# A change to a kernel

A Trainium2 kernel in raw Bass. Each change is traced through the code before it is run; then its result is given, and at the end why.

## The inputs

From the reference program:

~~~python
kernel_name = 'mk_conv_attn_hybrid_d2_conv_nhwc256_r4_432037'
~~~

The reference program's inputs, by name, type and shape:

~~~text
x: float32 [4, 16, 16, 64]
L0_conv_offset_w: float32 [3, 3, 64, 27]
L0_conv_offset_b: float32 [1, 1, 1, 27]
L0_conv_dcn_weight: float32 [64, 64, 3, 3]
L1_attn_w_qkv: float32 [768, 64]
L1_attn_w_out: float32 [64, 256]
L1_attn_b_out: float32 [64]
L1_attn_w1: float32 [256, 64]
L1_attn_wv: float32 [256, 64]
L1_attn_w2: float32 [64, 256]
L1_attn_ln1_g: float32 [64]
L1_attn_ln1_b: float32 [64]
L1_attn_ln2_g: float32 [64]
L1_attn_ln2_b: float32 [64]
L1_ffn_U_i: float32 [64, 64]
L1_ffn_V_i: float32 [64, 64]
L1_ffn_b_i: float32 [64]
L1_ffn_U_f: float32 [64, 64]
L1_ffn_V_f: float32 [64, 64]
L1_ffn_b_f: float32 [64]
L1_ffn_U_c: float32 [64, 64]
L1_ffn_V_c: float32 [64, 64]
L1_ffn_b_c: float32 [64]
L1_ffn_U_o: float32 [64, 64]
L1_ffn_V_o: float32 [64, 64]
L1_ffn_b_o: float32 [64]
~~~

## The kernel

This version passes the check below. Parts that the changes do not touch are left out, as marked.

~~~python
from contextlib import ExitStack
import numpy as np
import concourse.bass as bass
from concourse import mybir
F32 = mybir.dt.float32
BF16 = mybir.dt.bfloat16
ALU = mybir.AluOpType
ACT = mybir.ActivationFunctionType
AX = mybir.AxisListType
P = 128
B, SIDE, C = 4, 16, 64
N = SIDE * SIDE
TAPS = 9
OFFS = 3 * TAPS
OFFS2 = 2 * OFFS
ZC = TAPS * C // 2
HALVES = N // P
NHEADS, HD = 8, 32
HG = NHEADS * HD // P
HPG = NHEADS // HG
DFF = 256
FT = DFF // P
TT = 32
NT = N // TT
STEPS = TT
HC = C // 2
RING = 2 * STEPS
HATS_AT = 3
BATCH = 3
TOKENS_AT = (4, 7, 10)
CHANNELS_AT = (5, 8, 11)
KEYS_AT = (4, 7, 10)
VALUES_AT = (6, 9)
SLOTS = 2 * BATCH
TURNS = 3
UNIT_RING = 4
FIRST = -9
EXP_SHIFT = 20.0
HEADS = (11, 19)
FIRST_TILE_FROM = 18
PROJECT = 18
SUMMED = 21
WIDEN = 20
GELU = 20
PROJECTED = 19
GATED = 22
PRODUCT = 23
NARROW = 24
NARROWED = 26
STATS = (21, 26, 28)
AGGR = (22, 26, 29)
CENTRED = (24, 27)
SCALED = (25, 28, 30)
CELL_INPUT = 30
CELL_READY = 31
LEAD = 32
OUT_LAG = 2
GN_EPS = LN_EPS = 1e-5
COLS_LOAD = 4608
COLS_GROUPS = 4096
NS_STEP = 780
NS_FILL = 54
MOST = 3 * 512
COLS_EARLY = 512
NS_SCORES, NS_TURN, NS_WEIGH, NS_QUERIES = 570, 300, 320, 580
NS_PROJECT, NS_WIDEN, NS_NARROW, NS_INPUT, NS_PRELOAD, NS_STATES = 430, 545, 420, 140, 600, 210
K_ID, K_PAIR = 0, P
K_BASE = K_PAIR + P
K_GRID = K_BASE + HALVES * TAPS * 2
K_MASK = K_GRID + SIDE
K_END = K_MASK
CW_OW, CW_OB = 0, TAPS * OFFS2
CW_END = CW_OB + 1
AW_QKV, AW_OUT, AW_W1, AW_WV = 0, 768, 768 + HG * C, 768 + HG * C + DFF
AW_W2 = AW_WV + DFF
AW_BO = AW_W2 + FT * C
AW_END = AW_BO + 1
LW_V, LW_U, LW_END = 0, 3 * C, 6 * C
VEC_BO, VEC_G1, VEC_B1, VEC_G2, VEC_B2 = range(5)
def hybrid_kernel(nc, x_fm2, x_fm, conv_w, dcn_w, attn_w, lstm_w, vecs, consts, out):
    ctx = ExitStack()
    with ctx:
        def sb(name, shape, dt=F32):
            return ctx.enter_context(nc.sbuf_tensor(name, shape, dt))
        def bank(name):
            return ctx.enter_context(nc.psum_tensor(name, [P, 512], F32))
        def sem(name):
            return ctx.enter_context(nc.semaphore(name))
        X2 = sb("X2", [P, 2, N])
        X = sb("X", [C, B, N])
        CW = sb("CW", [P, CW_END])
        DW = sb("DW", [P, 2, TAPS * C])
        AW = sb("AW", [P, AW_END])
        LW = sb("LW", [C + 1, LW_END])
        VEC = sb("VEC", [P, 5, C])
        K = sb("K", [P, K_END])
# ... lines 97 to 99 left out
        grid = K[:, K_GRID:K_GRID + SIDE]
        OW = CW[:, CW_OW:CW_OB].rearrange("p (t o) -> p t o", t=TAPS)
        OB = CW[0:OFFS2, CW_OB:CW_OB + 1]
        gstat = sb("gstat", [P, 2, 6])
        gmv = sb("gmv", [P, 2, 2])
        gsq = sb("gsq", [P, 2, 1])
        gme = sb("gme", [P, 2, 2])
        gvar = sb("gvar", [P, 2, 1])
        grs = sb("grs", [P, 2, 1])
        XN = sb("XN", [P, 2, SIDE + 2, SIDE + 2])
        XC = sb("XC", [P, 2, N])
        OM = sb("OM", [OFFS2, 2, N])
        POS = sb("POS", [P, 2, B, TAPS, HALVES])
        MK = sb("MK", [P, B, TAPS, HALVES])
        HAT = sb("HAT", [P, 2, B, TAPS, HALVES, SIDE])
        A = sb("A", [P, SLOTS, HALVES, N])
        AT = sb("AT", [P, SLOTS, 2, HALVES, P])
        Z = sb("Z", [P, 2, B, TAPS, C])
        T0F = sb("T0F", [C, B, N])
        T0 = sb("T0", [P, NT, C])
        st0 = sb("st0", [P, B, HALVES, 6])
        mv0 = sb("mv0", [P, B, HALVES, 2])
        rs0 = sb("rs0", [P, B, HALVES])
        T0T = sb("T0T", [P, B, HALVES, C])
        YT = sb("YT", [P, B, HALVES, 2, C])
        Y = sb("Y", [P, NT, C])
        YB = sb("YB", [P, NT, C])
        TB = sb("TB", [P, NT, C])
        YF = sb("YF", [P, B, N])
        KF = sb("KF", [P, HG, B, N])
        V = sb("V", [P, B, HALVES, NHEADS * HD])
        QS = sb("QS", [P, HG, B, TT])
        nmax = sb("nmax", [P, UNIT_RING])
        rinv = sb("rinv", [P, UNIT_RING])
        E = sb("E", [P, UNIT_RING, N])
        ET = sb("ET", [P, 2, HALVES, P])
        O = sb("O", [P, HG, TT, B])
        AY = sb("AY", [P, P])
        R1 = sb("R1", [P, C])
        R2 = sb("R2", [P, C])
        X1 = sb("X1", [P, C])
        GE = sb("GE", [P, FT, P])
        FF = sb("FF", [P, FT, P])
        st = sb("st", [P, 3, 6])
        mv = sb("mv", [P, 3, 2])
        rs = sb("rs", [P, 3, 1])
        half_neg = sb("half_neg", [P, NT])
        T1 = sb("T1", [P, NT, C])
        LN3 = sb("LN3", [P, C])
        XT = sb("XT", [C + 1, NT, TT, B])
        VW = sb("VW", [P, 3, C])
        UW = sb("UW", [C + 1, 3, C])
        H = sb("H", [P, RING, B])
        SU = sb("SU", [C, B, 3])
        TO = sb("TO", [C, B])
        OUT = sb("OUT", [P, 2, C])
        FB = sb("FB", [P, 512], BF16)
# ... lines 157 to 161 left out
        b_x, b_y, b_k = banks[3], banks[6], banks[7]
        b_c0, b_c1, b_cs, b_s0, b_s1, b_et, b_pv, b_t = banks
        b_cell = [b_c0, b_c1]
        b_s = [b_s0, b_s1]
        b_s_first = [b_s1, b_c1, b_et]
        b_et_first, b_pv_first, b_pv_last = b_cs, b_c0, b_et
        CS = b_cs[C:P, 0:3 * B].rearrange("p (b q) -> p b q", q=3)
        TC = b_cs[C:P, 3 * B:4 * B]
        GT = b_cs[0:C, 0:3 * B].rearrange("p (b q) -> p b q", q=3)
        ld_x, ld_x1, ld_cw, ld_dw, ld_aw, ld_lw, ld_k, ld_v, zeroed, fb_zero, cs_zero = (sem(n) for n in (
            "ld_x", "ld_x1", "ld_cw", "ld_dw", "ld_aw", "ld_lw", "ld_k", "ld_v", "zeroed", "fb_zero", "cs_zero"))
        v_link = sem("v_link")
        p_link = sem("p_link")
        gn_sent, gn_avg, gn_var, gn_rs, xn_done, xc_done = (sem(n) for n in (
            "gn_sent", "gn_avg", "gn_var", "gn_rs", "xn_done", "xc_done"))
        om_mm, om_low, om_sb, omt_done, mask_act, dist, hat_abs, hat_act = (sem(n) for n in (
# ... lines 178 to 180 left out
        t0_mm, t0_sb, ln0_st, ln0_mv, ln0_rs, y_done, yt_mm, yf_done = (sem(n) for n in (
            "t0_mm", "t0_sb", "ln0_st", "ln0_mv", "ln0_rs", "y_done", "yt_mm", "yf_done"))
        t0_moved, y_moved, e_first = sem("t0_moved"), sem("y_moved"), sem("e_first")
        k_mm, k_sb, v_mm, v_sb, yb_done = (sem(n) for n in ("k_mm", "k_sb", "v_mm", "v_sb", "yb_done"))
        q_mm, q_done, s_mm, s_max, e_done, e_inv, e_norm, et_mm, et_sb, pv_mm, o_done = (sem(n) for n in (
            "q_mm", "q_done", "s_mm", "s_max", "e_done", "e_inv", "e_norm", "et_mm", "et_sb", "pv_mm", "o_done"))
        yf_mm, o_early = sem("yf_mm"), sem("o_early")
        y_mm, r_done, ay_done, h_mm, ge_done, ff_done, ff_mm, t_mv, t_rs, t1_done, ln3_done, xt_mm, xt_done = (
            sem(n) for n in ("y_mm", "r_done", "ay_done", "h_mm", "ge_done", "ff_done", "ff_mm", "t_mv",
                             "t_rs", "t1_done", "ln3_done", "xt_mm", "xt_done"))
        centred, x1_done = sem("centred"), sem("x1_done")
        s_neg, gated = sem("s_neg"), sem("gated")
        st_done = sem("st_done")
        tp_link = sem("tp_link")
        lw_done, ig_mm, o_mm, gates, o_gate, u_done, cell, tanh_c, h_done = (sem(n) for n in (
            "lw_done", "ig_mm", "o_mm", "gates", "o_gate", "u_done", "cell", "tanh_c", "h_done"))
        out_mm, out_add, stored = (sem(n) for n in ("out_mm", "out_add", "stored"))
        block = ctx.enter_context(nc.Block())
        GROUPS = [(b, k) for b in range(B) for k in range(TAPS)]
        UNITS = [(hg, b) for hg in range(HG) for b in range(B)]
        NU = len(UNITS)
        LAST = NT * STEPS
        def start(m):
            return m * STEPS - LEAD
        def at(g):
            return [(m, g - start(m)) for m in range(NT) if (FIRST if m else FIRST_TILE_FROM) <= g - start(m) < LEAD]
        def leaving(g):
            m, o = divmod(g - OUT_LAG, STEPS)
            return m - 1 if o == 0 and 1 <= m <= NT else None
        SCORES_AT = [-3] + [2 * u - 1 for u in range(1, NU)]
        EXP_AT = [2 * u for u in range(NU)]
        SUM_AT = [2 * u + 1 for u in range(NU)]
        TURN_AT = [2 * u + 2 for u in range(NU)]
        TURNED_AT = [2 * u + 3 for u in range(NU)]
        WEIGH_AT = [2 * u + 4 for u in range(NU)]
        def queries_at(m):
            return -6 if m == 1 else -9
        EVERY = range(start(0) + FIRST_TILE_FROM, LAST + OUT_LAG + 2)
        def unit(m, u):
            return UNITS[u] if m else (u % HG, u // HG)
        def score_bank(m, u):
            return b_s[u % 2] if m else b_s_first[u % 3]
        def sum_of(m, u):
            return score_bank(m, u)[:, N:N + 1]
        def normalised_on_pool(n):
            return n if n <= NU - 2 else max(NU, n) - 2
        def queries_ready(m):
            return B + m
        def gate_out(m, gate, rows, cols):
            half, place = ((0, 0), (0, P), (C, 0))[gate]
            return b_cell[m % 2][half + rows.start:half + rows.stop, place + cols.start:place + cols.stop]
        @block.sync
        def _(sp):
            sp.dma_start(X2[:], x_fm2).then_inc(ld_x, 16)
            sp.dma_start(CW[:], conv_w).then_inc(ld_cw, 16)
            sp.dma_start(DW[:], dcn_w).then_inc(ld_dw, 16)
            sp.dma_start(AW[:], attn_w).then_inc(ld_aw, 16)
            sp.dma_start(VEC[:], vecs.rearrange("(o v) c -> o v c", o=1).to_broadcast([P, 5, C])).then_inc(ld_v, 16)
            for b in range(B):
                sp.wait_ge(t0_sb, b + 1)
                for q in range(P // TT):
                    sp.dma_start(T0[b:P:B, q::P // TT, :], T0T[TT * q:TT * (q + 1), b, :, :]).then_inc(t0_moved, 16)
                sp.wait_ge(y_done, b + 1)
                for q in range(P // TT):
                    sp.dma_start(Y[b:P:B, q::P // TT, :], YT[TT * q:TT * (q + 1), b, :, 0, :]).then_inc(y_moved, 16)
            for m in range(NT):
                sp.wait_ge(out_add, m + 1)
                if m >= 1:
                    sp.wait_ge(stored, 16 * m)
                sp.dma_start(out[m], OUT[:, m % 2, :]).then_inc(stored, 16)
            sp.wait_ge(stored, NT * 16)
        @block.gpsimd
        def _(pool):
            def link(ins, n=[0]):
                n[0] += 1
                ins.then_inc(p_link, 1)
                pool.wait_ge(p_link, n[0])
            nc.gpsimd.memset(XN[:], 0.0).then_inc(zeroed, 1)
            nc.gpsimd.memset(half_neg[:], -0.5).then_inc(zeroed, 1)
            nc.gpsimd.memset(H[:], 0.0).then_inc(zeroed, 1)
            nc.gpsimd.memset(VW[:], 0.0).then_inc(zeroed, 1)
            nc.gpsimd.memset(XT[:], 1.0).then_inc(zeroed, 1)
            nc.gpsimd.memset(SU[:], 1.0).then_inc(zeroed, 1)
            nc.gpsimd.memset(AY[:], 0.0).then_inc(zeroed, 1)
            pool.wait_ge(gn_var, 1)
            link(nc.gpsimd.tensor_scalar(gvar[:], gvar[:], GN_EPS, None, ALU.add))
            nc.gpsimd.tensor_tensor(grs[:, :, 0], gvar[:, :, 0], half_neg[:, 0:2], ALU.pow).then_inc(gn_rs, 1)
            pool.wait_ge(ld_lw, 16)
            for g, s in ((0, 0.5), (1, 1.0), (2, 0.5)):
                nc.gpsimd.tensor_scalar(VW[0:C, g, :], LW[0:C, LW_V + C * g:LW_V + C * (g + 1)], 0.5 * s, None,
                                        ALU.mult).then_inc(lw_done, 1)
                nc.gpsimd.tensor_scalar(UW[:, g, :], LW[:, LW_U + C * g:LW_U + C * (g + 1)], s, None,
                                        ALU.mult).then_inc(lw_done, 1)
            def first_root(b):
                pool.wait_ge(ln0_mv, b + 1)
                link(nc.gpsimd.tensor_scalar(rs0[:, b, :], mv0[:, b, :, 1], LN_EPS, None, ALU.add))
                nc.gpsimd.tensor_tensor(rs0[:, b, :], rs0[:, b, :], half_neg[:, 0:HALVES], ALU.pow).then_inc(ln0_rs, 1)
            def residuals():
                pool.wait_ge(ld_v, 16)
                pool.wait_ge(y_moved, 16 * B * P // TT)
                nc.gpsimd.tensor_tensor(YB[:], Y[:], VEC[:, VEC_BO:VEC_BO + 1, :].to_broadcast([P, NT, C]),
                                        ALU.add).then_inc(yb_done, 1)
                pool.wait_ge(t0_moved, 16 * B * P // TT)
                nc.gpsimd.tensor_tensor(TB[:], T0[:], VEC[:, VEC_B2:VEC_B2 + 1, :].to_broadcast([P, NT, C]),
                                        ALU.add).then_inc(yb_done, 1)
            def inverse_root(m, j):
                i = 3 * m + j + 1
                pool.wait_ge(t_mv, i)
                nc.gpsimd.tensor_scalar(rs[:, j, :], mv[:, j, 1:2], LN_EPS, None, ALU.add).then_inc(tp_link, 1)
                pool.wait_ge(tp_link, i)
                nc.gpsimd.tensor_tensor(rs[:, j, :], rs[:, j, :], half_neg[:, 0:1], ALU.pow).then_inc(t_rs, 1)
            def normalised(m, u):
                i = NU * m + u
                pool.wait_ge(e_inv, i + 1)
                r = i % UNIT_RING
                nc.gpsimd.tensor_scalar(E[:, r, :], E[:, r, :], rinv[:, r:r + 1], 1.0, ALU.mult, ALU.mult
                                        ).then_inc(e_norm, 1)
            for b in range(B):
                first_root(b)
            for u in range(NU - 2):
                normalised(0, u)
            residuals()
            for g in EVERY:
                for m, o in at(g):
                    if m > 0 and o in SUM_AT:
                        normalised(m, SUM_AT.index(o))
                    if o in AGGR:
                        inverse_root(m, AGGR.index(o))
        @block.tensor
        def _(pe):
            def fill(cols, idle):
                while cols >= 128:
                    n = min(cols, 512)
                    nc.tensor.matmul(idle[:, 0:n], FB[:, 0:P], FB[:, 0:n], start=True, stop=True)
                    cols -= n
# ... lines 316 to 382 left out
            def channels(b):
                pe.wait_ge(y_done, b + 1)
                for h in range(HALVES):
                    mm = nc.tensor.transpose(b_x[:, P * h:P * (h + 1)], YT[:, b, h, :, :].rearrange("p d c -> p (d c)"),
                                             ident)
                mm.then_inc(yt_mm, 1)
            def keys_queries(b):
                pe.wait_ge(ld_aw, 16)
                pe.wait_ge(yf_done, b + 1)
                if b == 0:
                    pe.wait_ge(z_sb, 4 * B)
                else:
                    pe.wait_ge(v_sb, 2 * b)
                for hg in range(HG):
                    r = slice(C * hg, C * (hg + 1))
                    nc.tensor.matmul((b_y, b_k)[hg][:, 0:N], AW[r, AW_QKV + 256 + P * hg:AW_QKV + 256 + P * (hg + 1)],
                                     YF[r, b, :], start=True, stop=True).then_inc(k_mm, 1)
                for hg in range(HG):
                    if b == B - 1:
                        mm = nc.tensor.matmul(b_x[:, TT * hg:TT * (hg + 1)], AW[0:C, AW_QKV + P * hg:AW_QKV + P * (hg + 1)],
                                              YF[0:C, b, 0:TT], start=True, stop=True)
                    else:
                        r = slice(C * hg, C * (hg + 1))
                        mm = nc.tensor.matmul((b_y, b_k)[hg][:, N:N + TT], AW[r, AW_QKV + P * hg:AW_QKV + P * (hg + 1)],
                                              YF[r, b, 0:TT], start=True, stop=True)
                mm.then_inc(q_mm, 1)
            def values(b):
                pe.wait_ge(k_sb, 2 * (b + 1))
                pe.wait_ge(q_done, b + 1)
                for h in range(HALVES):
                    r = slice(C * h, C * (h + 1))
                    mm = nc.tensor.matmul((b_y, b_k)[h][:, 0:256], YF[r, b, P * h:P * (h + 1)],
                                          AW[r, AW_QKV + 512:AW_QKV + 768], start=True, stop=True)
                mm.then_inc(v_mm, 1)
# ... lines 417 to 423 left out
            def scores(m, u):
                hg, b = unit(m, u)
                i = NU * m + u
                if m == 0:
                    pe.wait_ge(k_sb, 2 * (b + 1))
                    pe.wait_ge(q_done, b + 1)
                elif u == 0:
                    pe.wait_ge(q_done, queries_ready(m))
                if i == 0:
                    pe.wait_ge(t0f_done, 2 * (B - 1))
                elif i == 1:
                    pe.wait_ge(at_sb, len(GROUPS))
                elif i == 2:
                    pe.wait_ge(t0f_done, 2 * B)
                elif m == 0:
                    pe.wait_ge(e_inv, i - 2)
                else:
                    pe.wait_ge(e_inv, i - 1)
                for h in range(HPG):
                    r = slice(HD * h, HD * (h + 1))
                    mm = nc.tensor.matmul(score_bank(m, u)[r, 0:N], QS[r, hg, b, :], KF[r, hg, b, :], start=True, stop=True)
                mm.then_inc(s_mm, 1)
            def turn_probs(m, u):
                i = NU * m + u
                if m >= 1 and u == 0:
                    pe.wait_ge(q_done, queries_ready(m))
                elif i >= 1:
                    pe.wait_ge(et_sb, i)
                if m == 0 and u >= NU - 2:
                    pe.wait_ge(e_first, u - (NU - 2) + 1)
                else:
                    pe.wait_ge(e_norm, normalised_on_pool(i + 1))
                for h in range(HALVES):
                    mm = nc.tensor.transpose((b_et if m else b_et_first)[:, P * h:P * (h + 1)],
                                             E[:, i % UNIT_RING, P * h:P * (h + 1)], ident)
                mm.then_inc(et_mm, 1)
            def weigh(m, u):
                hg, b = unit(m, u)
                i = NU * m + u
                pe.wait_ge(et_sb, i + 1)
                if m == 0:
                    pe.wait_ge(v_sb, 2 * (b + 1))
                if u == 0 and m >= 1:
                    pe.wait_ge(ff_done, m)
                if u == B and m >= 1:
                    pe.wait_ge(o_done, HG * m + 1)
                dst = b_pv if m else b_pv_last if b == B - 1 else b_pv_first
                if m == 0 and u == NU - HG:
                    pe.wait_ge(e_inv, NU - HG)
                for half in range(HALVES):
                    for h in range(HPG):
                        r = slice(HD * h, HD * (h + 1))
                        c = slice(P * hg + HD * h, P * hg + HD * (h + 1))
                        mm = nc.tensor.matmul(dst[r, P * hg + TT * b:P * hg + TT * (b + 1)],
                                              V[:, b, half, c], ET[:, i % 2, half, TT * h:TT * (h + 1)],
                                              start=(half == 0), stop=(half == HALVES - 1), skip_group_check=True)
                mm.then_inc(pv_mm, 1)
# ... lines 481 to 500 left out
            scores(0, 1)
            values(2)
            scores(0, 2)
            channels(3)
            keys_queries(3)
            turn_probs(0, 0)
            scores(0, 3)
            turn_probs(0, 1)
            weigh(0, 0)
            values(3)
            scores(0, 4)
            turn_probs(0, 2)
            weigh(0, 1)
            for u in range(5, NU):
                scores(0, u)
                turn_probs(0, u - 2)
                weigh(0, u - 3)
            for u in (NU - 2, NU - 1):
                turn_probs(0, u)
                weigh(0, u - 1)
            weigh(0, NU - 1)
            def project_turned(m, hg):
                pe.wait_ge(o_done, HG * m + hg + 1)
                if m == 0:
                    pe.wait_ge(o_early, HG)
# ... lines 526 to 548 left out
            def narrow(m):
                pe.wait_ge(ff_done, m + 1)
                for j in range(FT):
                    mm = nc.tensor.matmul(b_t[:, 0:C], FF[:, j, :], AW[:, AW_W2 + C * j:AW_W2 + C * (j + 1)],
                                          start=(j == 0), stop=(j == FT - 1))
                mm.then_inc(ff_mm, 1)
            def turn_input(m):
                pe.wait_ge(ln3_done, m + 1)
                nc.tensor.transpose(b_t[0:C, 0:P], LN3[:], ident).then_inc(xt_mm, 1)
            def turn_states(m):
                pe.wait_ge(h_done, STEPS * (m + 1))
                pe.wait_ge(xt_done, min(m + 2, NT))
                r = slice(STEPS * (m % 2), STEPS * (m % 2) + STEPS)
                nc.tensor.transpose(b_t[:, 0:C], H[0:C, r, :].rearrange("p s b -> p (s b)"), ident[0:C, 0:C]
                                    ).then_inc(out_mm, 1)
            def preload(m):
                pe.wait_ge(xt_done, m + 1)
                if m >= 2:
                    pe.wait_ge(gates, STEPS * (m - 1))
                    pe.wait_ge(o_gate, STEPS * (m - 1))
                else:
                    pe.wait_ge(lw_done, 6)
                    pe.wait_ge(zeroed, 7)
                for gate in range(3):
                    nc.tensor.matmul(gate_out(m, gate, slice(0, C), slice(0, P)), UW[:, gate, :],
                                     XT[:, m, :, :].rearrange("p s b -> p (s b)"), start=(gate != 1), stop=True,
                                     skip_group_check=True)
            def planned(g):
                ns = 0
                for m, o in at(g):
                    ns += NS_QUERIES * (o == queries_at(m)) + NS_SCORES * (o in SCORES_AT) + NS_WEIGH * (o in WEIGH_AT)
                    ns += NS_TURN * (o in TURN_AT) + NS_PROJECT * (o in (PROJECT, PROJECT + 1)) + NS_PROJECT // 2 * (o == PROJECT + 2)
                    ns += NS_WIDEN * (o in (WIDEN, WIDEN + 1)) + NS_NARROW * (o == NARROW)
                    ns += NS_INPUT * (o == CELL_INPUT) + NS_PRELOAD * (o == CELL_READY)
                return ns + NS_STATES * (leaving(g) is not None)
            def beside(g):
                for m, o in at(g):
                    if o == CELL_INPUT:
                        turn_input(m)
                    if o == CELL_READY:
                        preload(m)
                    if o == queries_at(m):
                        queries(m)
                    if m > 0 and o in SCORES_AT:
                        scores(m, SCORES_AT.index(o))
                    if m > 0 and o in WEIGH_AT:
                        weigh(m, WEIGH_AT.index(o))
                    if m > 0 and o in TURN_AT:
                        turn_probs(m, TURN_AT.index(o))
                    if o == PROJECT:
                        project_turned(m, 0)
                        (project_turned if m == 0 else project)(m, 1 if m == 0 else 0)
                    if o == PROJECT + 1:
                        (project if m == 0 else project_turned)(m, 0 if m == 0 else 1)
                    if o == PROJECT + 2:
                        project(m, 1)
                    if o == WIDEN:
                        widen(m, 0)
                    if o == WIDEN + 1:
                        widen(m, 1)
                    if o == NARROW:
                        narrow(m)
                if leaving(g) is not None:
                    turn_states(leaving(g))
            def gate_sums(m, s, gate):
                for r in (slice(0, HC), slice(HC, C)):
                    mm = nc.tensor.matmul(gate_out(m, gate, r, slice(B * s, B * (s + 1))), VW[0:C, gate, r],
                                          H[0:C, (STEPS * m + s - 1) % RING, :], start=False, stop=True,
                                          skip_group_check=True)
                return mm
            for g in EVERY:
                if 0 <= g < LAST:
                    m, s = divmod(g, STEPS)
                    if g >= 1:
                        pe.wait_ge(h_done, g)
                    gate_sums(m, s, 0)
                    gate_sums(m, s, 1).then_inc(ig_mm, 1)
                    idle = b_cell[(m + 1) % 2]
                    cols = min(P * ((NS_STEP - planned(g)) // NS_FILL), MOST)
                    if g == LAST - 1:
                        cols = 0
                    gate_sums(m, s, 2).then_inc(o_mm, 1)
                    fill(cols, idle)
                elif start(0) + PROJECT <= g < start(0) + CELL_READY and not start(0) + PROJECT <= g <= start(0) + PROJECT + 2:
                    fill(COLS_EARLY if g < start(0) + NARROWED else MOST, b_cell[1])
                beside(g)
        @block.scalar
        def _(act):
# ... lines 637 to 645 left out
            def z_out(i):
                b, pt = divmod(i, 2)
                for m in range(2):
                    act.wait_ge(z_mm, 2 * i + m + 1)
                    nc.scalar.copy(Z[:, pt, b, :, :].rearrange("p k f -> p (k f)")[:, ZC * m:ZC * (m + 1)],
                                   b_z[2 * (i % 3) + m][:, 0:ZC]).then_inc(z_sb, 1)
# ... lines 652 to 661 left out
            def hats_abs(b):
                v = HAT[:, :, b, :, :, :].rearrange("p d k h v -> p d (k h v)")
                act.wait_ge(dist, b + 1)
                nc.scalar.activation(v, v, ACT.Abs).then_inc(hat_abs, 1)
            def hats_relu(b):
                v = HAT[:, :, b, :, :, :].rearrange("p d k h v -> p d (k h v)")
                act.wait_ge(hat_abs, b + 1)
                nc.scalar.activation(v, v, ACT.Relu, bias=1.0, scale=-1.0).then_inc(hat_act, 1)
# ... lines 670 to 675 left out
            def tokens_out(b):
                act.wait_ge(t0_mm, b + 1)
                act.wait_ge(ln0_st, b + 1)
                nc.scalar.copy(T0T[:, b, :, :].rearrange("p h c -> p (h c)"), b_x[:, 0:P]).then_inc(t0_sb, 1)
            def channels_out(b):
                act.wait_ge(yt_mm, b + 1)
                nc.scalar.copy(YF[:, b, :], b_x[:, 0:N]).then_inc(yf_done, 1)
            def keys_out(b):
                for hg in range(HG if b < B - 1 else 1):
                    act.wait_ge(k_mm, 2 * b + hg + 1)
                    if hg == 0 and b < B - 1:
                        act.wait_ge(q_done, b + 1)
                    nc.scalar.copy(KF[:, hg, b, :], (b_y, b_k)[hg][:, 0:N]).then_inc(k_sb, 1)
            def values_out(b):
                act.wait_ge(v_mm, b + 1)
                for h in range(HALVES if b < B - 2 else 1):
                    nc.scalar.copy(V[:, b, h, :], (b_y, b_k)[h][:, 0:256]).then_inc(v_sb, 1)
            def exponents(m, u):
                i = NU * m + u
                act.wait_ge(s_max, i + 1)
                if i >= UNIT_RING:
                    act.wait_ge(et_mm, i - UNIT_RING + 1)
                r = i % UNIT_RING
                nc.scalar.activation(E[:, r, :], score_bank(m, u)[:, 0:N], ACT.Sigmoid, bias=nmax[:, r:r + 1],
                                     accum_out=sum_of(m, u)).then_inc(e_done, 1)
            def turned(m, u):
                i = NU * m + u
                act.wait_ge(et_mm, i + 1)
                if i >= 2:
                    act.wait_ge(pv_mm, i - 1)
                nc.scalar.copy(ET[:, i % 2, :, :].rearrange("p h q -> p (h q)"), (b_et if m else b_et_first)[:, 0:N]
                               ).then_inc(et_sb, 1)
            for g, (b, k) in enumerate(GROUPS):
                if k == HATS_AT and b + 1 < B:
# ... lines 710 to 737 left out
            exponents(0, 3)
            values_out(3)
            turned(0, 2)
            for u in range(4, NU):
                exponents(0, u)
                turned(0, u - 1)
            turned(0, NU - 1)
            def queries_out(m):
                act.wait_ge(q_mm, B + m)
                act.wait_ge(s_mm, NU * m)
                nc.scalar.mul(QS[:].rearrange("p g b t -> p (g b t)"), b_et[:, 0:2 * P], HD ** -0.5).then_inc(q_done, 1)
            def gelu(m):
                act.wait_ge(h_mm, 2 * m + 1)
                ge = GE[:].rearrange("p j q -> p (j q)")
                nc.scalar.activation(ge, b_t[:, 0:FT * P], ACT.Erf, scale=2 ** -0.5).then_inc(ge_done, 1)
# ... lines 753 to 779 left out
        def _(dve):
            def link(ins, n=[0]):
                n[0] += 1
                ins.then_inc(v_link, 1)
                dve.wait_ge(v_link, n[0])
            nc.vector.memset(FB[:], 0.0).then_inc(fb_zero, 1)
            dve.wait_ge(ld_x, 16)
            for j in range(2):
                ins = nc.vector.bn_stats(gstat[:, j, :], X2[:, j, :])
            link(ins)
            for j in range(2):
                ins = nc.vector.bn_aggr(gmv[:, j, :], gstat[:, j, :])
# ... lines 792 to 830 left out
            def masked(b):
                dve.wait_ge(hat_act, b + 1)
                v = HAT[:, 0, b, :, :, :].rearrange("p k h v -> p (k h) v")
                m = MK[:, b, :, :].rearrange("p k h -> p (k h)")
                link(nc.vector.tensor_tensor(v, v, m[:, :, None].to_broadcast([P, TAPS * HALVES, SIDE]), ALU.mult))
            def sampled(b):
                dve.wait_ge(cv_mm, TAPS * (b + 1))
                if b == 0:
                    dve.wait_ge(ld_x1, 16)
                low, high = (b_cv[b % 2][C * i:C * (i + 1), 0:N] for i in range(2))
                nc.vector.tensor_tensor(T0F[:, b, :], low, X[:, b, :], ALU.add).then_inc(t0f_done, 1)
                dve.wait_ge(t0f_done, 2 * b + 1)
                nc.vector.tensor_tensor(T0F[:, b, :], high, T0F[:, b, :], ALU.add).then_inc(t0f_done, 1)
            def token_stats(b):
                dve.wait_ge(t0_mm, b + 1)
                for h in range(HALVES):
                    ins = nc.vector.bn_stats(st0[:, b, h, :], b_x[:, C * h:C * (h + 1)])
                ins.then_inc(ln0_st, 1)
                dve.wait_ge(ln0_st, b + 1)
                for h in range(HALVES):
                    ins = nc.vector.bn_aggr(mv0[:, b, h, :], st0[:, b, h, :])
                ins.then_inc(ln0_mv, 1)
            def token_norm(b):
                dve.wait_ge(ln0_rs, b + 1)
                dve.wait_ge(t0_sb, b + 1)
                for h in range(HALVES):
                    ins = nc.vector.tensor_scalar(YT[:, b, h, :, :], T0T[:, b, h, None, :].to_broadcast([P, 2, C]),
                                                  mv0[:, b, h, 0:1], rs0[:, b, h:h + 1], ALU.subtract, ALU.mult)
                ins.then_inc(y_done, 1)
            def first_queries(b):
                dve.wait_ge(q_mm, b + 1)
                if b == B - 1:
                    ins = nc.vector.tensor_scalar(QS[:, :, b, :], b_x[:, 0:HG * TT].rearrange("p (g t) -> p g t", g=HG),
                                                  HD ** -0.5, None, ALU.mult)
                else:
                    for hg in range(HG):
                        ins = nc.vector.tensor_scalar(QS[:, hg, b, :], (b_y, b_k)[hg][:, N:N + TT], HD ** -0.5, None,
                                                      ALU.mult)
                ins.then_inc(q_done, 1)
            def last_keys():
                dve.wait_ge(k_mm, 2 * B)
                nc.vector.tensor_copy(KF[:, 1, B - 1, :], b_k[:, 0:N]).then_inc(k_sb, 1)
            def second_values(b):
                dve.wait_ge(v_mm, b + 1)
                nc.vector.tensor_copy(V[:, b, 1, :], b_k[:, 0:256]).then_inc(v_sb, 1)
# ... lines 876 to 894 left out
            def normalised(u):
                dve.wait_ge(e_inv, u + 1)
                r = u % UNIT_RING
                nc.vector.tensor_scalar(E[:, r, :], E[:, r, :], rinv[:, r:r + 1], None, ALU.mult).then_inc(e_first, 1)
# ... lines 899 to 920 left out
            def heads_early(hg):
                dve.wait_ge(pv_mm, NU - HG)
                nc.vector.tensor_copy(O[:, hg, :, 0:B - 1].rearrange("p t b -> p b t"),
                                      b_pv_first[:, P * hg:P * hg + TT * (B - 1)].rearrange("p (b t) -> p b t", b=B - 1)
                                      ).then_inc(o_early, 1)
            def heads_last(hg):
                dve.wait_ge(pv_mm, NU)
                nc.vector.tensor_copy(O[:, hg, :, B - 1], b_pv_last[:, P * hg + TT * (B - 1):P * (hg + 1)]).then_inc(o_done, 1)
            token_norm(2)
            sampled(3)
            first_queries(2)
# ... lines 932 to 956 left out
            normalised(7)
            for hg in range(HG):
                heads_early(hg)
            for hg in range(HG):
                heads_last(hg)
            def heads_out(m, hg):
                dve.wait_ge(pv_mm, NU * m + B * (hg + 1))
                dve.wait_ge(y_mm, m)
                nc.vector.tensor_copy(O[:, hg, :, :].rearrange("p t b -> p b t"),
                                      b_pv[:, P * hg:P * (hg + 1)].rearrange("p (b t) -> p b t", b=B)).then_inc(o_done, 1)
            def norm_stats(m, j, src):
                nc.vector.bn_stats(st[:, j, :], src).then_inc(st_done, 1)
            def norm_aggr(m, j):
                dve.wait_ge(st_done, 3 * m + j + 1)
                nc.vector.bn_aggr(mv[:, j, :], st[:, j, :]).then_inc(t_mv, 1)
            def norm_apply(m, j, dst, src):
                dve.wait_ge(t_rs, 3 * m + j + 1)
                return nc.vector.tensor_scalar(dst, src, mv[:, j, 0:1], rs[:, j, :], ALU.subtract, ALU.mult)
            def centre(m, j, r, gain):
                dve.wait_ge(t_mv, 3 * m + j + 1)
                nc.vector.scalar_tensor_tensor(out=r, in0=r, scalar=mv[:, j, 0:1], in1=VEC[:, gain, :],
                                               op0=ALU.subtract, op1=ALU.mult).then_inc(centred, 1)
            def scale(m, j, dst, r, bias):
                dve.wait_ge(centred, 2 * m + j + 1)
                dve.wait_ge(t_rs, 3 * m + j + 1)
                return nc.vector.scalar_tensor_tensor(out=dst, in0=r, scalar=rs[:, j, :], in1=bias,
                                                      op0=ALU.mult, op1=ALU.add)
            def beside_gates(g):
                for m, o in at(g):
# ... lines 986 to 992 left out
                        heads_out(m, HEADS.index(o))
                    if o == SUMMED:
                        dve.wait_ge(y_mm, m + 1)
                        if m == 0:
                            dve.wait_ge(yb_done, 1)
                        nc.vector.tensor_tensor(R1[:], b_et[:, 0:C], YB[:, m, :], ALU.add).then_inc(r_done, 1)
                    if m == 0 and o == AGGR[0]:
                        norm_aggr(m, 0)
# ... lines 1001 to 1022 left out
                    if o == CENTRED[1]:
                        centre(m, 1, R2[:], VEC_G2)
                    if o == SCALED[1]:
                        if m == 0:
                            dve.wait_ge(yb_done, 2)
                        scale(m, 1, T1[:, m, :], R2[:], TB[:, m, :]).then_inc(t1_done, 1)
                    if o == AGGR[2]:
                        norm_aggr(m, 2)
# ... lines 1031 to 1132 left out
def kernel(**inputs):
# ... lines 1134 to 1137 left out
    args = [nc.dram_tensor(f"in_{n}", a.shape, F32, kind="ExternalInput").ap() for n, a in arrays.items()]
    out = nc.dram_tensor("out_0_dram", (NT, P, C), F32, kind="ExternalOutput").ap()
# ... lines 1140 to 1144 left out
~~~

## The check

Each version is built for the chip and then run in the instruction-level simulator with its race detector on. The run must end, and the outputs must be finite and agree with the reference within bounds. A version can fail by a data race, a semaphore race, a deadlock, NaN or inf, wrong values, a read of memory that it has not written, or a refusal by the build. The simulator fills memory that was never written with NaN and refuses most reads of bytes that still belong to an earlier tile. The race detector takes semaphore waits and drains, with what follows from them, as order. Queue order serves between TensorE's matmuls and transposes, except in the row-tile case below; on another engine it does not order a compute instruction's write after an earlier compute instruction's read, whatever the distance. It also counts as data races, when nothing orders them, two engines on one PSUM bank and 32-partition quadrant, reads included; two matmuls from different row tiles of one tiling mode into one bank and quadrant; and two Pool instructions in which different Q7 cores both read or both write the same 16 partitions, the cores being counted from each operand's start partition. A wait on an engine's compute instruction covers its earlier compute instructions. Most reads of SBUF or PSUM bytes last written under another tensor's name are refused, padding included.

## Change 1, to the kernel above

~~~diff
--- before.py
+++ after.py
@@ -33,11 +33,13 @@
 VALUES_AT = (6, 9)
 SLOTS = 2 * BATCH
 TURNS = 3
+SOON = 2
 UNIT_RING = 4
 FIRST = -9
 EXP_SHIFT = 20.0
 HEADS = (11, 19)
 FIRST_TILE_FROM = 18
+RESIDUALS = 16
 PROJECT = 18
 SUMMED = 21
 WIDEN = 20
@@ -100,7 +102,7 @@
         grid = K[:, K_GRID:K_GRID + SIDE]
         OW = CW[:, CW_OW:CW_OB].rearrange("p (t o) -> p t o", t=TAPS)
         OB = CW[0:OFFS2, CW_OB:CW_OB + 1]
-        gstat = sb("gstat", [P, 2, 6])
+        gstat = sb("gstat", [P, 2, 9])
         gmv = sb("gmv", [P, 2, 2])
         gsq = sb("gsq", [P, 2, 1])
         gme = sb("gme", [P, 2, 2])
@@ -117,7 +119,7 @@
         Z = sb("Z", [P, 2, B, TAPS, C])
         T0F = sb("T0F", [C, B, N])
         T0 = sb("T0", [P, NT, C])
-        st0 = sb("st0", [P, B, HALVES, 6])
+        st0 = sb("st0", [P, B, HALVES, 9])
         mv0 = sb("mv0", [P, B, HALVES, 2])
         rs0 = sb("rs0", [P, B, HALVES])
         T0T = sb("T0T", [P, B, HALVES, C])
@@ -140,7 +142,7 @@
         X1 = sb("X1", [P, C])
         GE = sb("GE", [P, FT, P])
         FF = sb("FF", [P, FT, P])
-        st = sb("st", [P, 3, 6])
+        st = sb("st", [P, 3, 9])
         mv = sb("mv", [P, 3, 2])
         rs = sb("rs", [P, 3, 1])
         half_neg = sb("half_neg", [P, NT])
@@ -163,15 +165,15 @@
         b_c0, b_c1, b_cs, b_s0, b_s1, b_et, b_pv, b_t = banks
         b_cell = [b_c0, b_c1]
         b_s = [b_s0, b_s1]
-        b_s_first = [b_s1, b_c1, b_et]
+        b_s_first = [b_s1, b_c1, b_et, b_s1, b_c1, b_s0, b_pv, b_t]
         b_et_first, b_pv_first, b_pv_last = b_cs, b_c0, b_et
         CS = b_cs[C:P, 0:3 * B].rearrange("p (b q) -> p b q", q=3)
         TC = b_cs[C:P, 3 * B:4 * B]
         GT = b_cs[0:C, 0:3 * B].rearrange("p (b q) -> p b q", q=3)
         ld_x, ld_x1, ld_cw, ld_dw, ld_aw, ld_lw, ld_k, ld_v, zeroed, fb_zero, cs_zero = (sem(n) for n in (
             "ld_x", "ld_x1", "ld_cw", "ld_dw", "ld_aw", "ld_lw", "ld_k", "ld_v", "zeroed", "fb_zero", "cs_zero"))
+        eps_set = sem("eps_set")
         v_link = sem("v_link")
-        p_link = sem("p_link")
         gn_sent, gn_avg, gn_var, gn_rs, xn_done, xc_done = (sem(n) for n in (
             "gn_sent", "gn_avg", "gn_var", "gn_rs", "xn_done", "xc_done"))
         om_mm, om_low, om_sb, omt_done, mask_act, dist, hat_abs, hat_act = (sem(n) for n in (
@@ -191,7 +193,6 @@
         centred, x1_done = sem("centred"), sem("x1_done")
         s_neg, gated = sem("s_neg"), sem("gated")
         st_done = sem("st_done")
-        tp_link = sem("tp_link")
         lw_done, ig_mm, o_mm, gates, o_gate, u_done, cell, tanh_c, h_done = (sem(n) for n in (
             "lw_done", "ig_mm", "o_mm", "gates", "o_gate", "u_done", "cell", "tanh_c", "h_done"))
         out_mm, out_add, stored = (sem(n) for n in ("out_mm", "out_add", "stored"))
@@ -219,7 +220,9 @@
         def unit(m, u):
             return UNITS[u] if m else (u % HG, u // HG)
         def score_bank(m, u):
-            return b_s[u % 2] if m else b_s_first[u % 3]
+            return b_s[u % 2] if m else b_s_first[u]
+        def turned_bank(m, u):
+            return b_et[:, 0:N] if m else b_et_first[:, N * (u % 2):N * (u % 2 + 1)]
         def sum_of(m, u):
             return score_bank(m, u)[:, N:N + 1]
         def normalised_on_pool(n):
@@ -251,10 +254,6 @@
             sp.wait_ge(stored, NT * 16)
         @block.gpsimd
         def _(pool):
-            def link(ins, n=[0]):
-                n[0] += 1
-                ins.then_inc(p_link, 1)
-                pool.wait_ge(p_link, n[0])
             nc.gpsimd.memset(XN[:], 0.0).then_inc(zeroed, 1)
             nc.gpsimd.memset(half_neg[:], -0.5).then_inc(zeroed, 1)
             nc.gpsimd.memset(H[:], 0.0).then_inc(zeroed, 1)
@@ -262,8 +261,8 @@
             nc.gpsimd.memset(XT[:], 1.0).then_inc(zeroed, 1)
             nc.gpsimd.memset(SU[:], 1.0).then_inc(zeroed, 1)
             nc.gpsimd.memset(AY[:], 0.0).then_inc(zeroed, 1)
+            pool.wait_ge(zeroed, 7)
             pool.wait_ge(gn_var, 1)
-            link(nc.gpsimd.tensor_scalar(gvar[:], gvar[:], GN_EPS, None, ALU.add))
             nc.gpsimd.tensor_tensor(grs[:, :, 0], gvar[:, :, 0], half_neg[:, 0:2], ALU.pow).then_inc(gn_rs, 1)
             pool.wait_ge(ld_lw, 16)
             for g, s in ((0, 0.5), (1, 1.0), (2, 0.5)):
@@ -273,22 +272,19 @@
                                         ALU.mult).then_inc(lw_done, 1)
             def first_root(b):
                 pool.wait_ge(ln0_mv, b + 1)
-                link(nc.gpsimd.tensor_scalar(rs0[:, b, :], mv0[:, b, :, 1], LN_EPS, None, ALU.add))
-                nc.gpsimd.tensor_tensor(rs0[:, b, :], rs0[:, b, :], half_neg[:, 0:HALVES], ALU.pow).then_inc(ln0_rs, 1)
-            def residuals():
-                pool.wait_ge(ld_v, 16)
-                pool.wait_ge(y_moved, 16 * B * P // TT)
-                nc.gpsimd.tensor_tensor(YB[:], Y[:], VEC[:, VEC_BO:VEC_BO + 1, :].to_broadcast([P, NT, C]),
-                                        ALU.add).then_inc(yb_done, 1)
-                pool.wait_ge(t0_moved, 16 * B * P // TT)
-                nc.gpsimd.tensor_tensor(TB[:], T0[:], VEC[:, VEC_B2:VEC_B2 + 1, :].to_broadcast([P, NT, C]),
-                                        ALU.add).then_inc(yb_done, 1)
+                nc.gpsimd.tensor_tensor(rs0[:, b, :], mv0[:, b, :, 1], half_neg[:, 0:HALVES], ALU.pow).then_inc(ln0_rs, 1)
+            def residuals(m):
+                if m == 0:
+                    pool.wait_ge(ld_v, 16)
+                    pool.wait_ge(y_moved, 16 * B * P // TT)
+                nc.gpsimd.tensor_tensor(YB[:, m, :], Y[:, m, :], VEC[:, VEC_BO, :], ALU.add).then_inc(yb_done, 1)
+                if m == 0:
+                    pool.wait_ge(t0_moved, 16 * B * P // TT)
+                nc.gpsimd.tensor_tensor(TB[:, m, :], T0[:, m, :], VEC[:, VEC_B2, :], ALU.add).then_inc(yb_done, 1)
             def inverse_root(m, j):
                 i = 3 * m + j + 1
                 pool.wait_ge(t_mv, i)
-                nc.gpsimd.tensor_scalar(rs[:, j, :], mv[:, j, 1:2], LN_EPS, None, ALU.add).then_inc(tp_link, 1)
-                pool.wait_ge(tp_link, i)
-                nc.gpsimd.tensor_tensor(rs[:, j, :], rs[:, j, :], half_neg[:, 0:1], ALU.pow).then_inc(t_rs, 1)
+                nc.gpsimd.tensor_tensor(rs[:, j, :], mv[:, j, 1:2], half_neg[:, 0:1], ALU.pow).then_inc(t_rs, 1)
             def normalised(m, u):
                 i = NU * m + u
                 pool.wait_ge(e_inv, i + 1)
@@ -299,9 +295,11 @@
                 first_root(b)
             for u in range(NU - 2):
                 normalised(0, u)
-            residuals()
+            residuals(0)
             for g in EVERY:
                 for m, o in at(g):
+                    if m > 0 and o == RESIDUALS:
+                        residuals(m)
                     if m > 0 and o in SUM_AT:
                         normalised(m, SUM_AT.index(o))
                     if o in AGGR:
@@ -435,8 +433,10 @@
                     pe.wait_ge(at_sb, len(GROUPS))
                 elif i == 2:
                     pe.wait_ge(t0f_done, 2 * B)
+                elif m == 0 and i <= 4:
+                    pe.wait_ge(e_inv, i - 2)
                 elif m == 0:
-                    pe.wait_ge(e_inv, i - 2)
+                    pe.wait_ge((q_done, v_sb, v_sb)[i - 5], (B, 2 * B, 2 * B)[i - 5])
                 else:
                     pe.wait_ge(e_inv, i - 1)
                 for h in range(HPG):
@@ -447,14 +447,16 @@
                 i = NU * m + u
                 if m >= 1 and u == 0:
                     pe.wait_ge(q_done, queries_ready(m))
-                elif i >= 1:
+                elif m == 0 and i >= 2:
+                    pe.wait_ge(et_sb, i - 1)
+                elif m >= 1:
                     pe.wait_ge(et_sb, i)
                 if m == 0 and u >= NU - 2:
                     pe.wait_ge(e_first, u - (NU - 2) + 1)
                 else:
                     pe.wait_ge(e_norm, normalised_on_pool(i + 1))
                 for h in range(HALVES):
-                    mm = nc.tensor.transpose((b_et if m else b_et_first)[:, P * h:P * (h + 1)],
+                    mm = nc.tensor.transpose(turned_bank(m, u)[:, P * h:P * (h + 1)],
                                              E[:, i % UNIT_RING, P * h:P * (h + 1)], ident)
                 mm.then_inc(et_mm, 1)
             def weigh(m, u):
@@ -501,7 +503,9 @@
             scores(0, 1)
             values(2)
             scores(0, 2)
+            fill(COLS_EARLY, b_pv_first)
             channels(3)
+            fill(COLS_EARLY, b_pv_first)
             keys_queries(3)
             turn_probs(0, 0)
             scores(0, 3)
@@ -511,11 +515,14 @@
             scores(0, 4)
             turn_probs(0, 2)
             weigh(0, 1)
-            for u in range(5, NU):
-                scores(0, u)
-                turn_probs(0, u - 2)
-                weigh(0, u - 3)
-            for u in (NU - 2, NU - 1):
+            scores(0, 5)
+            turn_probs(0, 3)
+            weigh(0, 2)
+            scores(0, 6)
+            scores(0, 7)
+            for u in range(4, NU):
+                if u >= NU - 2:
+                    fill(COLS_EARLY, b_x)
                 turn_probs(0, u)
                 weigh(0, u - 1)
             weigh(0, NU - 1)
@@ -561,6 +568,10 @@
                 r = slice(STEPS * (m % 2), STEPS * (m % 2) + STEPS)
                 nc.tensor.transpose(b_t[:, 0:C], H[0:C, r, :].rearrange("p s b -> p (s b)"), ident[0:C, 0:C]
                                     ).then_inc(out_mm, 1)
+            def preloaded(m, gate, steps, start):
+                return nc.tensor.matmul(gate_out(m, gate, slice(0, C), slice(B * steps.start, B * steps.stop)),
+                                        UW[:, gate, :], XT[:, m, steps, :].rearrange("p s b -> p (s b)"), start=start,
+                                        stop=True, skip_group_check=True)
             def preload(m):
                 pe.wait_ge(xt_done, m + 1)
                 if m >= 2:
@@ -570,9 +581,12 @@
                     pe.wait_ge(lw_done, 6)
                     pe.wait_ge(zeroed, 7)
                 for gate in range(3):
-                    nc.tensor.matmul(gate_out(m, gate, slice(0, C), slice(0, P)), UW[:, gate, :],
-                                     XT[:, m, :, :].rearrange("p s b -> p (s b)"), start=(gate != 1), stop=True,
-                                     skip_group_check=True)
+                    mm = preloaded(m, gate, slice(0, SOON if m == 0 else STEPS), gate != 1)
+                    if m == 0 and gate:
+                        mm.then_inc((ig_mm, o_mm)[gate - 1], 1)
+            def preload_rest():
+                for gate in range(3):
+                    preloaded(0, gate, slice(SOON, STEPS), False)
             def planned(g):
                 ns = 0
                 for m, o in at(g):
@@ -621,16 +635,19 @@
                     m, s = divmod(g, STEPS)
                     if g >= 1:
                         pe.wait_ge(h_done, g)
-                    gate_sums(m, s, 0)
-                    gate_sums(m, s, 1).then_inc(ig_mm, 1)
+                        gate_sums(m, s, 0)
+                        gate_sums(m, s, 1).then_inc(ig_mm, 1)
+                    else:
+                        preload_rest()
                     idle = b_cell[(m + 1) % 2]
                     cols = min(P * ((NS_STEP - planned(g)) // NS_FILL), MOST)
                     if g == LAST - 1:
                         cols = 0
-                    gate_sums(m, s, 2).then_inc(o_mm, 1)
+                    if g >= 1:
+                        gate_sums(m, s, 2).then_inc(o_mm, 1)
                     fill(cols, idle)
-                elif start(0) + PROJECT <= g < start(0) + CELL_READY and not start(0) + PROJECT <= g <= start(0) + PROJECT + 2:
-                    fill(COLS_EARLY if g < start(0) + NARROWED else MOST, b_cell[1])
+                elif start(0) + PROJECT + 2 < g < start(0) + CELL_INPUT:
+                    fill(COLS_EARLY if g < start(0) + NARROWED or g == start(0) + CELL_INPUT - 1 else MOST, b_cell[1])
                 beside(g)
         @block.scalar
         def _(act):
@@ -703,7 +720,7 @@
                 act.wait_ge(et_mm, i + 1)
                 if i >= 2:
                     act.wait_ge(pv_mm, i - 1)
-                nc.scalar.copy(ET[:, i % 2, :, :].rearrange("p h q -> p (h q)"), (b_et if m else b_et_first)[:, 0:N]
+                nc.scalar.copy(ET[:, i % 2, :, :].rearrange("p h q -> p (h q)"), turned_bank(m, u)
                                ).then_inc(et_sb, 1)
             for g, (b, k) in enumerate(GROUPS):
                 if k == HATS_AT and b + 1 < B:
@@ -738,10 +755,12 @@
             exponents(0, 3)
             values_out(3)
             turned(0, 2)
+            exponents(0, 4)
+            turned(0, 3)
+            for u in range(5, NU):
+                exponents(0, u)
             for u in range(4, NU):
-                exponents(0, u)
-                turned(0, u - 1)
-            turned(0, NU - 1)
+                turned(0, u)
             def queries_out(m):
                 act.wait_ge(q_mm, B + m)
                 act.wait_ge(s_mm, NU * m)
@@ -783,9 +802,14 @@
                 ins.then_inc(v_link, 1)
                 dve.wait_ge(v_link, n[0])
             nc.vector.memset(FB[:], 0.0).then_inc(fb_zero, 1)
+            for tile, added in ((gstat[:], N * GN_EPS), (st0[:].rearrange("p b h s -> p (b h) s"), C * LN_EPS),
+                                (st[:], C * LN_EPS)):
+                nc.vector.memset(tile[:, :, 6:8], 0.0).then_inc(eps_set, 1)
+                nc.vector.memset(tile[:, :, 8:9], added).then_inc(eps_set, 1)
             dve.wait_ge(ld_x, 16)
             for j in range(2):
-                ins = nc.vector.bn_stats(gstat[:, j, :], X2[:, j, :])
+                ins = nc.vector.bn_stats(gstat[:, j, 0:6], X2[:, j, :])
+            dve.wait_ge(eps_set, 6)
             link(ins)
             for j in range(2):
                 ins = nc.vector.bn_aggr(gmv[:, j, :], gstat[:, j, :])
@@ -844,7 +868,7 @@
             def token_stats(b):
                 dve.wait_ge(t0_mm, b + 1)
                 for h in range(HALVES):
-                    ins = nc.vector.bn_stats(st0[:, b, h, :], b_x[:, C * h:C * (h + 1)])
+                    ins = nc.vector.bn_stats(st0[:, b, h, 0:6], b_x[:, C * h:C * (h + 1)])
                 ins.then_inc(ln0_st, 1)
                 dve.wait_ge(ln0_st, b + 1)
                 for h in range(HALVES):
@@ -923,9 +947,10 @@
                 nc.vector.tensor_copy(O[:, hg, :, 0:B - 1].rearrange("p t b -> p b t"),
                                       b_pv_first[:, P * hg:P * hg + TT * (B - 1)].rearrange("p (b t) -> p b t", b=B - 1)
                                       ).then_inc(o_early, 1)
-            def heads_last(hg):
+            def heads_last():
                 dve.wait_ge(pv_mm, NU)
-                nc.vector.tensor_copy(O[:, hg, :, B - 1], b_pv_last[:, P * hg + TT * (B - 1):P * (hg + 1)]).then_inc(o_done, 1)
+                nc.vector.tensor_copy(O[:, :, :, B - 1], b_pv_last[:, 0:HG * P].rearrange("p (g b t) -> p g b t", g=HG, b=B)
+                                      [:, :, B - 1, :]).then_inc(o_done, HG)
             token_norm(2)
             sampled(3)
             first_queries(2)
@@ -957,15 +982,14 @@
             normalised(7)
             for hg in range(HG):
                 heads_early(hg)
-            for hg in range(HG):
-                heads_last(hg)
+            heads_last()
             def heads_out(m, hg):
                 dve.wait_ge(pv_mm, NU * m + B * (hg + 1))
                 dve.wait_ge(y_mm, m)
                 nc.vector.tensor_copy(O[:, hg, :, :].rearrange("p t b -> p b t"),
                                       b_pv[:, P * hg:P * (hg + 1)].rearrange("p (b t) -> p b t", b=B)).then_inc(o_done, 1)
             def norm_stats(m, j, src):
-                nc.vector.bn_stats(st[:, j, :], src).then_inc(st_done, 1)
+                nc.vector.bn_stats(st[:, j, 0:6], src).then_inc(st_done, 1)
             def norm_aggr(m, j):
                 dve.wait_ge(st_done, 3 * m + j + 1)
                 nc.vector.bn_aggr(mv[:, j, :], st[:, j, :]).then_inc(t_mv, 1)
@@ -993,8 +1017,7 @@
                         heads_out(m, HEADS.index(o))
                     if o == SUMMED:
                         dve.wait_ge(y_mm, m + 1)
-                        if m == 0:
-                            dve.wait_ge(yb_done, 1)
+                        dve.wait_ge(yb_done, 2 * m + 1)
                         nc.vector.tensor_tensor(R1[:], b_et[:, 0:C], YB[:, m, :], ALU.add).then_inc(r_done, 1)
                     if m == 0 and o == AGGR[0]:
                         norm_aggr(m, 0)
@@ -1023,8 +1046,7 @@
                     if o == CENTRED[1]:
                         centre(m, 1, R2[:], VEC_G2)
                     if o == SCALED[1]:
-                        if m == 0:
-                            dve.wait_ge(yb_done, 2)
+                        dve.wait_ge(yb_done, 2 * m + 2)
                         scale(m, 1, T1[:, m, :], R2[:], TB[:, m, :]).then_inc(t1_done, 1)
                     if o == AGGR[2]:
                         norm_aggr(m, 2)
~~~

### Trace

1. The hunks in order.
- New constants `SOON = 2`, `RESIDUALS = 16`.
- `gstat`, `st0`, `st` widen from 6 to 9 columns.
- `b_s_first` grows to eight banks; `eps_set` is added; `p_link` and `tp_link` go.
- `score_bank(0, u)` indexes by `u`; `turned_bank` splits `b_cs` into two halves.
- Pool: `link` and the epsilon adds go; `wait_ge(zeroed, 7)` is added; `residuals(m)` works per tile.
- `scores`, `turn_probs`: new waits for tile 0.
- Tile 0 order on TensorE: fills into `b_pv_first` and `b_x`, with `scores(0, 7)` earlier.
- `preload` is split into `preloaded` and `preload_rest`; step 0 loses `gate_sums`; the early fill window shrinks.
- ScalarE: `exponents(0, 5..7)` move ahead of `turned(0, 4..7)`.
- VectorE: memsets of columns 6:9; `bn_stats` writes `0:6`; `heads_last` is merged; `yb_done` waits are per tile.

2. Bank names. `b_c0, b_c1, b_cs, b_s0, b_s1, b_et, b_pv, b_t = banks` gives banks 0 to 7. So `b_x = banks[3] = b_s0`, `b_y = banks[6] = b_pv`, `b_k = banks[7] = b_t`. Score banks for units 0 to 7 are 4, 1, 5, 4, 1, 3, 6, 7.

3. New score waits.
- Unit 5 overwrites `b_x`. Its last reader is `first_queries(3)`, which raises `q_done` to 4, and the wait is `q_done >= B = 4`. `channels_out(3)` is covered by `yf_done` in `keys_queries(3)`.
- Units 6 and 7 overwrite `b_y` and `b_k` after `v_sb >= 8`. The increments are 2+2 for b = 0, 1 and 1+1 each for b = 2, 3, which makes 8, so every value copy is done.
- Units 3 and 4 keep `e_inv >= i - 2` for banks 4 and 1.
All three cases are closed by their waits.

4. Fills into `b_pv_first` (bank 0). Is an earlier reader still on bank 0? The assignment of `b_z` and `b_cv` is left out. `scores(0, 0..2)` have already waited `t0f_done >= 2*B` and `at_sb >= len(GROUPS)`, and `keys_queries(0)` waited `z_sb >= 4*B`, which covers the printed early readers. The fills precede `weigh(0, 0)`, whose `start=(half == 0)` restarts its own group.

5. Fills into `b_x` at u = 6 and 7. Bank 3 now holds unit 5's scores and `sum_of(0, 5)` at column 256, and the fill writes columns 0:512. Before the first fill TensorE has waited `e_norm >= normalised_on_pool(6) = 6` in `turn_probs(0, 5)`. That is Pool's `normalised(0, 5)`, which waited `e_inv >= 6`. `inverse_sum` is left out; on its name and use, `e_inv = 6` follows the read of unit 5's sum, which follows the exponent. The chain of waits orders the fill.

6. `turned_bank`. Does TensorE write one half of bank 2 while ScalarE reads the other? For `m == 0 and i >= 2` the wait is now `et_sb >= i - 1`, and for i = 1 no `et_sb` wait remains. `turned(0, u)` raises `et_sb` to u+1. So `turn_probs(0, i)` by its own wait follows only `turned(0, i-2)`. Both halves, `b_cs[:, 0:256]` and `b_cs[:, 256:512]`, lie in one 2 KiB bank over all 128 partitions. The Trainium skill, page "PSUM — Partial Sum Buffer", states that a different address in the same bank and quadrant still collides, and that guarding must be by bank and quadrant.

7. Running the TensorE order.
- The sequence is `turn_probs(0, 0)`, `scores(0, 3)`, `turn_probs(0, 1)`, `weigh(0, 0)`.
- `turned(0, 0)` waits `et_mm >= 1` and reads `b_cs[:, 0:256]`.
- `turn_probs(0, 1)` writes `b_cs[:, 256:512]` after `e_inv >= 1` (from `scores(0, 3)`) and `e_norm >= 2`.
- `e_norm = 2` follows `e_inv = 2`, which follows `exponents(0, 1)` on ScalarE. It would cover `turned(0, 0)` only if that copy stood before `exponents(0, 1)` in ScalarE's program.
- That order is in the left-out lines 710 to 737. The printed tail `exponents(0, 3)`, `values_out(3)`, `turned(0, 2)` shows `turned(u-1)` after `exponents(u)` for u = 3, but the first pair is not printed.

8. A pair wholly in printed lines. The new ScalarE order is `exponents(0, 3)`, `values_out(3)`, `turned(0, 2)`, `exponents(0, 4)`, `turned(0, 3)`, `exponents(0, 5..7)`, `turned(0, 4..7)`. TensorE runs `turn_probs(0, 2)`, `weigh(0, 1)`, `scores(0, 5)`, `turn_probs(0, 3)`, `weigh(0, 2)`.
- `weigh(0, 1)` waits `et_sb >= 2`, which covers `turned(0, 1)` only.
- `scores(0, 5)` waits on `q_done`, raised on VectorE.
- `turn_probs(0, 3)` waits `et_sb >= 2` and `e_norm >= 4`, which traces back to `exponents(0, 3)`, ahead of `turned(0, 2)`.
- The wait for `turned(0, 2)`, `et_sb >= 3`, comes only in `weigh(0, 2)`, after the transposes.
So the write to `b_cs[:, 256:512]` and ScalarE's read of `b_cs[:, 0:256]` have no order.

9. The later trips. `turn_probs(0, 5)` follows `weigh(0, 3)` (`et_sb >= 4`), waits `et_sb >= 4` and `e_norm >= 6`, tracing to `exponents(0, 5)`. `turned(0, 4)` comes after `exponents(0, 7)`, so nothing orders it against this write. `turn_probs(0, 7)` waits `et_sb >= 6` and runs beside `turned(0, 6)` in the same way. The check counts two engines on one bank and quadrant as a data race whatever the columns, so these pairs fail on every schedule.

10. Deadlock test of the new ScalarE order. `exponents(0, i)` waits `et_mm >= i - 3`: unit 7 needs `turn_probs(0, 3)`, issued before `scores(0, 6)`. `weigh(0, 2)` needs `turned(0, 2)`, `weigh(0, 3)` needs `turned(0, 3)`, both ahead of exponents 5 to 7. `turn_probs(0, 5)` needs `e_norm >= 6`, reachable after `exponents(0, 5)`. No cycle appears.

11. Epsilon columns. Six memsets raise `eps_set` to 6, and `dve.wait_ge(eps_set, 6)` stands before the first `bn_aggr`, so all nine columns are written before any read. Whether `bn_aggr` accepts nine columns and adds a count-zero triple's third entry to the variance, the Trainium skill does not say; a refusal at build is possible but not shown. `pool.wait_ge(zeroed, 7)` orders `half_neg` before the `pow`.

12. Remaining places.
- `residuals(m)` adds 2 to `yb_done` per tile, matching `2*m + 1` and `2*m + 2`.
- `preload(0)` writes 8 columns per gate; gate 0's `start=True` clears the bits of quadrants 0 and 1, gate 2's those of 2 and 3, so `preload_rest` with `start=False` overwrites.
- `preload_rest` writes `b_c0` at g = 0 with no wait, while `ig_mm` and `o_mm` have already released the step-0 readers of that bank. Those readers are left out; this is a likely second conflict, met later.
- `heads_last` adds `HG = 2` to `o_done` at once; an engine increment of 2 is new, and the total stays the same.

13. Weighing. The bank-2 conflict between `turn_probs(0, 3)` and `turned(0, 2)`, repeated at units 5 and 7 and probably already at unit 1, is certain from printed lines. The `b_c0` conflict is later and less sure. A build refusal over the nine-column `bn_aggr` or the increment of 2 would come first but is only possible. The forecast is a data race on PSUM bank `b_cs`.

Verdict before the run: it fails with a data race (chance of passing: 4 in 100).

### Result

The version failed with a data race.

~~~text
PsumBankConflict: PSUM bank conflict (core 0): Activation READ(bank2) and the earlier PE WRITE(bank2) both use PSUM bank 2, partitions 0-31, and nothing orders them: the earlier instruction is PE instruction #323 and engine Activation is only synchronized with PE instructions through #317.
Prior Instruction I-830 :  PE Matmult out=[dt.float32@bank2_set+384:[[512, 128], [1, 128]]] in=[dt.float32@K_set:[[308, 128], [1, 128]], dt.float32@E_set+384:[[1024, 128], [1, 128]]] start_tensor_calc=True stop_tensor_calc=True is_transpose=True tile_size=(128, 128) tile_position=(0, 0)  update:S[et_mm]++1
Current Instruction I-4743 : ACT TensorCopy wait:S[et_mm]>=1 out=[dt.float32@ET_set:[[512, 128], [1, 256]]] in=[dt.float32@bank2_set:[[512, 128], [1, 256]]]  update:S[et_sb]++1
~~~

## Trying a fix

Steps 6 and 7 found it: PE #323, bank2+384, is `turn_probs(0, 1)`; I-4743 is `turned(0, 0)`, synchronized with PE through #317. Both halves need `et_sb >= i`, since they share a bank. Step 12's likely `preload_rest` slip needs `gates` and `o_gate` waits.

~~~diff
--- before.py
+++ after.py
@@ -448,7 +448,5 @@
                 if m >= 1 and u == 0:
                     pe.wait_ge(q_done, queries_ready(m))
-                elif m == 0 and i >= 2:
-                    pe.wait_ge(et_sb, i - 1)
-                elif m >= 1:
+                elif i >= 1:
                     pe.wait_ge(et_sb, i)
                 if m == 0 and u >= NU - 2:
@@ -586,4 +584,6 @@
                         mm.then_inc((ig_mm, o_mm)[gate - 1], 1)
             def preload_rest():
+                pe.wait_ge(gates, 1)
+                pe.wait_ge(o_gate, 1)
                 for gate in range(3):
                     preloaded(0, gate, slice(SOON, STEPS), False)
~~~

Every tile 0 transpose now follows the copy of the unit before it, and `turned(0, 4)` stays reachable because scores 5 to 7 are issued earlier. The step 0 readers need only what `preload(0)` wrote, and TensorE has no work in `beside(0)`, so the added waits should not deadlock. Risks are left-out readers of the reassigned banks, the order of the vector program, and the nine-column `bn_aggr`. A pass is more likely than not. Chance of passing: 77 in 100.

The patched version passed the check.

The pass confirms that `et_sb >= i` closes the bank 2 race; it is real order, though the patched version was not run on a chip. The overlap that the two halves of `b_cs` were to give is lost. "Every tile 0 transpose" means units 1 to 7, since unit 0 has no predecessor. The waits in `preload_rest` rest on left-out readers and were not tested alone; if `o_gate` counts the readers of gate 2, as its name suggests, its wait is needed only before gate 2.

## Why change 1 failed

Two engines that nothing orders can collide on one PSUM bank and 32-partition quadrant even at disjoint columns: the Trainium skill page "PSUM — Partial Sum Buffer" states it, and the check counts it as a data race. Before the change, `elif i >= 1: pe.wait_ge(et_sb, i)` held each such transpose until the previous copy had ended. The change made the wait `et_sb >= i - 1` for tile 0 and left none for i = 1.

A chip would be harmed whenever the two accesses overlap: that page reports `PSUM_COLLISION` and mostly wrong data for the reader (not run).

The trace in hindsight. Step 6 decided it. Step 7 named the reported pair but left it open, because ScalarE's order there is left out; the message settles that nothing orders it. The pairs of steps 8 and 9 were not reached. Steps 9 and 13 passed over units 2, 4 and 6, whose transposes also have no printed order after `turned(0, 1)`, `turned(0, 3)` and `turned(0, 5)`. Step 1 is wrong on one count: `b_s_first` has eight entries but names six banks, as the list in step 2 shows. The build accepted the nine-column `bn_aggr` of step 11 and the increment of 2 of step 12, and the patched version keeps both; whether the epsilon reaches the variance is not shown apart from that pass. Steps 4 and 5 rested on left-out lines. The second conflict on `b_c0` in step 12 was a guess about unprinted readers, and no run reports it. The patched version waits for `gates` and `o_gate` in `preload_rest`, which fits that guess; a version without these two waits, but with the first fault mended, was not run.

To carry over. When a change double-buffers inside one PSUM bank by column halves and loosens the producer's wait, check that TensorE's write to one half is still ordered against another engine's read of the other half, starting with the first trip. Disjoint columns of one bank and quadrant give no separation.
